# A change to a kernel

A Trainium2 kernel in Tile. Each change is traced through the code before it is run; then its result is given, and at the end why.

## The inputs

The reference program's inputs, by name, type and shape:

~~~text
x: float32 [16, 128, 256]
ctx_2048: float32 [16, 128, 256]
L0_attn_Wq: float32 [256, 2048]
L0_attn_bq: float32 [2048]
L0_attn_Wcmp: float32 [256, 1]
L0_attn_bcmp: float32 [1]
L0_attn_Wk: float32 [256, 128]
L0_attn_bk: float32 [128]
L0_attn_Wv: float32 [256, 128]
L0_attn_bv: float32 [128]
L0_attn_Wlk: float32 [256, 2048]
L0_attn_blk: float32 [2048]
L0_attn_Wlv: float32 [256, 2048]
L0_attn_blv: float32 [2048]
L0_attn_qn_w: float32 [128]
L0_attn_kn_w: float32 [128]
L0_attn_Wo: float32 [2048, 256]
L0_attn_bo: float32 [256]
L0_xattn_Wq: float32 [256, 256]
L0_xattn_bq: float32 [256]
L0_xattn_Wkv: float32 [256, 512]
L0_xattn_bkv: float32 [512]
L0_xattn_Wp: float32 [256, 256]
L0_xattn_bp: float32 [256]
L0_ffn_w_gate_up: float32 [2048, 256]
L0_ffn_w_down: float32 [256, 1024]
L1_attn_Wq: float32 [256, 256]
L1_attn_Wk: float32 [256, 256]
L1_attn_Wv: float32 [256, 256]
L1_attn_Wo: float32 [256, 256]
L1_xattn_context_lens: int32 [1]
L1_xattn_Wq: float32 [256, 256]
L1_xattn_bq: float32 [256]
L1_xattn_gq: float32 [256]
L1_xattn_Wk: float32 [256, 256]
L1_xattn_bk: float32 [256]
L1_xattn_gk: float32 [256]
L1_xattn_Wv: float32 [256, 256]
L1_xattn_bv: float32 [256]
L1_xattn_Wk_img: float32 [256, 256]
L1_xattn_bk_img: float32 [256]
L1_xattn_gk_img: float32 [256]
L1_xattn_Wv_img: float32 [256, 256]
L1_xattn_bv_img: float32 [256]
L1_xattn_Wo: float32 [256, 256]
L1_xattn_bo: float32 [256]
L1_ffn_gate_w: float32 [16, 256]
L1_ffn_w1: float32 [16, 352, 256]
L1_ffn_w2: float32 [16, 256, 176]
L1_ffn_shared_w1: float32 [704, 256]
L1_ffn_shared_w2: float32 [256, 352]
~~~

## The kernel

This version passes the check below. Parts that the changes do not touch are left out, as marked.

~~~python
import math
from contextlib import ExitStack
import numpy as np
import concourse.bass as bass
import concourse.tile as tile
from concourse import mybir
from concourse._compat import with_exitstack
from concourse.masks import make_identity
F32 = mybir.dt.float32
BF16 = mybir.dt.bfloat16
U8 = mybir.dt.uint8
U16 = mybir.dt.uint16
# ... lines 13 to 15 left out
PSUM = bass.MemoryType.PSUM
P = 128
HID = 256
NB = 16
NT = NB * P
NG = 4
G = 512
# ... lines 23 to 30 left out
def decoder(ctx: ExitStack, tc: tile.TileContext, w: dict, out: bass.AP):
    nc = tc.nc
    const = ctx.enter_context(tc.tile_pool(name="const", bufs=1))
# ... lines 34 to 38 left out
    xs = [const.tile([P, HID], F32, name=f"x{t}") for t in range(NB)]
# ... lines 40 to 55 left out
    def load_w(pool, name, engine=None):
# ... lines 57 to 59 left out
        (engine or nc.sync).dma_start(out=t, in_=ap.rearrange("(k p) n -> p k n", p=P))
# ... lines 61 to 67 left out
    def rsqrt(dst, src, scale, eps):
        nc.scalar.activation(dst, src, AF.Ln, bias=eps, scale=scale)
        nc.scalar.activation(dst, dst, AF.Exp, scale=-0.5)
    def norm(g, last=False):
        mv = stat.tile([P, 4, 2], F32, tag="ln_mv", name="ln_mv")
        for i in range(4):
            st = stat.tile([P, 6], F32, tag="ln_st", name="ln_st")
            nc.vector.bn_stats(out=st, in_=xs[4 * g + i])
# ... lines 76 to 78 left out
        for i in range(4):
            t = 4 * g + i
            nc.vector.tensor_scalar(
                xs[t], xs[t], mv[:, i, 0:1], rstd[:, i : i + 1], ALU.subtract, ALU.mult
            )
            if last:
                nc.sync.dma_start(out=out[t * P : (t + 1) * P, :], in_=xs[t])
    def norm_T(g, k, psum, tag):
        pt = psum.tile([P, 4, P], F32, tag=tag, name="ln_pt")
        for i in range(4):
            nc.tensor.transpose(pt[:, i, :], xs[4 * g + i][:, k * P : (k + 1) * P], ident)
        nc.scalar.copy(xT[g][:, k, :], pt.rearrange("p a b -> p (a b)"))
    pair_mv = {}
    def norm_pair_stats(t):
        if t % 2 == 0:
            pair_mv[t // 2] = stat.tile([P, 2, 2], F32, tag="np_mv", name="np_mv")
        st = stat.tile([P, 6], F32, tag="ln_st", name="ln_st")
        nc.vector.bn_stats(out=st, in_=xs[t])
        nc.vector.bn_aggr(out=pair_mv[t // 2][:, t % 2, :], in_=st)
    def norm_pair(q):
        mv = pair_mv.pop(q)
        rstd = stat.tile([P, 2], F32, tag="np_rstd", name="np_rstd")
        nc.gpsimd.tensor_scalar(rstd, mv[:, :, 1], 1.0, 1e-5, ALU.mult, ALU.add)
        nc.gpsimd.tensor_tensor(rstd, rstd, mhalf, ALU.pow)
        shift = stat.tile([P, 2], F32, tag="np_shift", name="np_shift")
        nc.gpsimd.tensor_scalar(shift, mv[:, :, 0], -1.0, 0.0, ALU.mult, ALU.add)
        nc.gpsimd.tensor_tensor(shift, shift, rstd, ALU.mult)
        for i in range(2):
            x = xs[2 * q + i]
            nc.gpsimd.tensor_scalar(x, x, rstd[:, i : i + 1], shift[:, i : i + 1], ALU.mult, ALU.add)
    def norm_pair_T(q, psum, tag):
        pt = psum.tile([P, 2, 2, P], F32, tag=tag, name="ln_pt")
        for k in range(2):
            for i in range(2):
                nc.tensor.transpose(pt[:, k, i, :], xs[2 * q + i][:, k * P : (k + 1) * P], ident)
        return pt
    def norm_pair_xT(q, pt):
        at = slice((q % 2) * 2 * P, (q % 2) * 2 * P + 2 * P)
# ... lines 117 to 122 left out
    NH, D = 16, 128
    NC4 = P // 4
    NK = NC4 + P
    with ExitStack() as ph:
        pool = ph.enter_context(tc.tile_pool(name="l0a", bufs=1))
        wk = ph.enter_context(tc.tile_pool(name="l0a_k", bufs=2))
        ps = ph.enter_context(tc.tile_pool(name="l0a_ps", bufs=2, space=PSUM))
        wcmp = pool.tile([P, 2, 1], F32, name="wcmp")
        nc.sync.dma_start(out=wcmp, in_=w["L0_attn_Wcmp"].rearrange("(k p) n -> p k n", p=P))
        rope_t = pool.tile([P, 4, 32], F32, name="rope_t")
        nc.sync.dma_start(out=rope_t, in_=w["rope"])
        bcmp = load_row(pool, w["L0_attn_bcmp"], "bcmp")
        bk_c = load_row(pool, w["L0_attn_bk"], "bk_c")
        bv_c = load_row(pool, w["L0_attn_bv"], "bv_c")
        qn = load_row(pool, w["L0_attn_qn_w"], "qn")
        kn = load_row(pool, w["L0_attn_kn_w"], "kn")
        wts, bias = {}, {}
        for hg in range(4):
            cols = slice(hg * G, (hg + 1) * G)
            for nm in ("Wlk", "Wq", "Wlv"):
                t = wts[nm, hg] = pool.tile([P, 2, G], F32, name=f"{nm}_{hg}")
                nc.sync.dma_start(
                    out=t, in_=w[f"L0_attn_{nm}"].rearrange("(k p) n -> p k n", p=P)[:, :, cols]
                )
            for nm in ("blk", "bq"):
                bias[nm, hg] = load_row(pool, w[f"L0_attn_{nm}"][cols], f"{nm}_{hg}")
            if hg == 0:
                wk_c = load_w(pool, "L0_attn_Wk")
                wv_c = load_w(pool, "L0_attn_Wv")
            t = wts["Wo", hg] = pool.tile([P, 4, HID], F32, name=f"Wo_{hg}")
            nc.sync.dma_start(out=t, in_=w["L0_attn_Wo"][cols, :].rearrange("(h p) n -> p h n", p=P))
        blv = pool.tile([P, NH], F32, name="blv")
        nc.gpsimd.dma_start(out=blv, in_=w["L0_attn_blv"].rearrange("(h p) -> p h", p=P))
        bo = load_row(pool, w["L0_attn_bo"], "bo0")
        for t in range(NB):
            nc.sync.dma_start(out=xs[t], in_=w["x"][t * P : (t + 1) * P, :])
        mask = pool.tile([P, 2, NK], BF16, name="mask")
        nc.gpsimd.memset(mask, 0.0)
        for h in range(2):
            for cols, base, step in ((slice(0, NC4), -3, -4), (slice(NC4, NK), 0, -1)):
                nc.gpsimd.affine_select(
                    out=mask[:, h, cols],
                    in_=mask[:, h, cols],
                    compare_op=ALU.is_ge,
                    fill=NEG,
                    base=base,
                    pattern=[[step, cols.stop - cols.start]],
                    channel_multiplier=1,
                )
        gains = pool.tile([P, 64], F32, name="gains")
        nc.vector.tensor_tensor(gains, qn[:, 64:128], kn[:, 64:128], ALU.mult)
        def rope_tables(gain, at, scale, name):
            a = pool.tile([P, 2, 32], F32, name=f"{name}_a")
            b = pool.tile([P, 2, 32], F32, name=f"{name}_b")
            cos, sin = rope_t[:, at, :], rope_t[:, at + 1, :]
            for o, s, wt, k in (
                (a[:, 0, :], cos, gain[:, 0:32], scale),
                (a[:, 1, :], sin, gain[:, 0:32], scale),
                (b[:, 0, :], sin, gain[:, 32:64], -scale),
                (b[:, 1, :], cos, gain[:, 32:64], scale),
            ):
                nc.vector.scalar_tensor_tensor(o, s, k, wt, ALU.mult, ALU.mult)
            return a, b
        nc.vector.tensor_scalar_mul(gains, gains, 1.0 / math.sqrt(D))
        rope_q = rope_tables(qn, 0, 1.0, "rq")
        rope_k = rope_tables(kn, 0, 1.0 / math.sqrt(D), "rk")
        rope_c = rope_tables(kn, 2, 1.0 / math.sqrt(D), "rc")
        def rope(dst, y, tables):
            a, b = tables
            nh = y.shape[1]
            ta = wk.tile([P, 4, 2, 32], F32, tag="rope_a", name="rope_a")
            tb = wk.tile([P, 4, 2, 32], F32, tag="rope_b", name="rope_b")
            ta, tb = ta[:, :nh], tb[:, :nh]
            nc.vector.tensor_tensor(ta, bc(y[:, :, 0:32], 2, 2), bc(a, 1, nh), ALU.mult)
            nc.gpsimd.tensor_tensor(tb, bc(y[:, :, 32:64], 2, 2), bc(b, 1, nh), ALU.mult)
            nc.vector.tensor_tensor(
                dst[:, :, 0:64],
                ta.rearrange("p h a b -> p h (a b)"),
                tb.rearrange("p h a b -> p h (a b)"),
                ALU.add,
            )
        entT = pool.tile([P, 2, NB * NC4], F32, name="entT")
        ckT = pool.tile([P, NB * NC4], F32, name="ckT")
        wcmp_b = pool.tile([P, 2, P], F32, name="wcmp_b")
        nc.vector.tensor_copy(wcmp_b, wcmp.to_broadcast([P, 2, P]))
# ... lines 208 to 213 stand in the diff
                nc.tensor.matmul(
                    pl.rearrange("p c r -> p (c r)"), lhsT=wcmp_b[:, k, :], rhs=xT[g][:, k, :], start=k == 0, stop=k == 1
                )
            lg = wk.tile([P, P, 4], F32, tag="big0", name="lg", bufs=1)
            nc.vector.tensor_scalar(lg, pl, bcmp, None, ALU.add)
            return lg
        def entry_weights(lg):
            mx = wk.tile([P, P], F32, tag="mx0", name="mx0", bufs=1)
            nc.vector.tensor_reduce(mx, lg, AX.X, ALU.max)
            nc.vector.tensor_tensor(lg, lg, bc(mx, 2, 4), ALU.subtract)
            nc.scalar.activation(lg, lg, AF.Exp)
            nc.vector.tensor_reduce(mx, lg, AX.X, ALU.add)
            nc.vector.reciprocal(mx, mx)
            nc.vector.tensor_tensor(lg, lg, bc(mx, 2, 4), ALU.mult)
        def entry_sums(g, lg, k):
            we = wk.tile([P, P, 4], F32, tag="big1", name="we", bufs=1)
            nc.gpsimd.tensor_tensor(we, lg, xT[g][:, k, :].rearrange("p (c r) -> p c r", r=4), ALU.mult)
            nc.vector.tensor_reduce(entT[:, k, g * P : (g + 1) * P], we, AX.X, ALU.add)
        def entry_keys(g):
            pk = ps.tile([P, D], F32, tag="proj", name="pk")
            for k in range(2):
                nc.tensor.matmul(
                    pk, lhsT=entT[:, k, g * P : (g + 1) * P], rhs=wk_c[:, k, :], start=k == 0, stop=k == 1
                )
            ck = wk.tile([P, 1, D], F32, tag="ck", name="ck", bufs=1)
            nc.vector.tensor_tensor(ck[:, 0, :], pk, bk_c, ALU.add)
            sq = wk.tile([P, D], F32, tag="cksq", name="cksq", bufs=1)
            ss = stat.tile([P, 1], F32, tag="ckss", name="ckss")
            nc.scalar.activation(sq, ck[:, 0, :], AF.Square, accum_out=ss)
            rs = stat.tile([P, 1], F32, tag="ckrs", name="ckrs")
            rsqrt(rs, ss, 1.0 / D, eps6)
            nc.vector.tensor_scalar(ck, ck, rs, None, ALU.mult)
            rope(ck, ck, rope_c)
            nc.vector.tensor_tensor(ck[:, 0, 64:128], ck[:, 0, 64:128], gains, ALU.mult)
            return ck
        def entry_keysT(g, ck):
            pt = ps.tile([P, P], F32, tag="tp", name="pt0")
            nc.tensor.transpose(pt, ck[:, 0, :], ident)
            nc.scalar.copy(ckT[:, g * P : (g + 1) * P], pt)
        def entry_values(b):
            pv = ps.tile([P, D], F32, tag="tp", name="pv0")
            for k in range(2):
                ent = wk.tile([P, 4, NC4], F32, tag="ent", name="ent")
                nc.gpsimd.tensor_copy(ent, bc(entT[:, k, b * NC4 : (b + 1) * NC4], 1, 4))
                nc.tensor.matmul(
                    pv, lhsT=ent.rearrange("p a b -> p (a b)"), rhs=wv_c[:, k, :], start=k == 0, stop=k == 1
                )
            for h in range(4):
                r = slice(NC4 * h, NC4 * h + NC4)
                nc.vector.tensor_tensor(cvz[b % 3][r, h, :], pv[r], bv_c[r], ALU.add)
        def project(b, hg, nm):
            pp = ps.tile([P, 4, D], F32, tag="proj", name="proj")
            for k in range(2):
                nc.tensor.matmul(
                    pp.rearrange("p h d -> p (h d)"), lhsT=xTt(b, k), rhs=wts[nm, hg][:, k, :], start=k == 0, stop=k == 1
                )
            return pp
        def normed(b, hg, st, nm, bn, n):
            pp = project(b, hg, nm)
            t = st[nm] = wk.tile([P, 4, D], F32, tag=f"raw_{nm}", name=f"raw_{nm}")
            nc.vector.tensor_tensor(t, pp, bias[bn, hg].rearrange("p (h d) -> p h d", h=4), ALU.add)
            sq = wk.tile([P, 4, D], F32, tag="sq", name="sq")
            nc.scalar.activation(sq, t, AF.Square)
            nc.vector.tensor_reduce(st["ss"][:, n, :], sq, AX.X, ALU.add)
            rope(t, t, (rope_k, rope_q)[n])
            if n == 0:
                nc.gpsimd.tensor_tensor(t[:, :, 64:128], t[:, :, 64:128], bc(gains, 1, 4), ALU.mult)
        def norms(st):
            rs = st["rs"] = stat.tile([P, 2, 4], F32, tag="rms_rs", name="rms_rs")
            rsqrt(rs, st["ss"], 1.0 / D, eps6)
            nc.gpsimd.tensor_tensor(st["Wlk"], st["Wlk"], bc(rs[:, 0, :], 2, D), ALU.mult)
        def values(b, hg, st):
            pp = project(b, hg, "Wlv")
            t = st["Wlv"] = wk.tile([P, 4, D], F32, tag="raw_Wlv", name="raw_Wlv", bufs=3)
            nc.scalar.copy(t, pp)
        def transposed(b, st):
            kT = st["kT"] = wk.tile([P, 4, NK], F32, tag="kT", name="kT")
            nc.gpsimd.tensor_copy(kT[:, :, 0:NC4], bc(ckT[:, b * NC4 : (b + 1) * NC4], 1, 4))
            qT = st["qT"] = wk.tile([P, 4, P], F32, tag="qT", name="qT")
            for nm, dst in (("Wlk", kT[:, :, NC4:NK]), ("Wq", qT)):
                pt = ps.tile([P, 4, P], F32, tag="tp", name="tp_qk")
                for h in range(4):
                    nc.tensor.transpose(pt[:, h, :], st[nm][:, h, :], ident)
                nc.scalar.copy(dst, pt)
        def scores(st):
            sc = ps.tile([P, 2, G], F32, tag="sc", name="sc", bufs=1)
            for j in range(2):
                nc.tensor.matmul(
                    sc[:, j, 0 : 2 * NK], lhsT=ident16, rhs=mask.rearrange("p a b -> p (a b)"), start=True, stop=False
                )
                for h in range(2):
                    nc.tensor.matmul(
                        sc[:, j, h * NK : (h + 1) * NK],
                        lhsT=st["qT"][:, 2 * j + h, :],
                        rhs=st["kT"][:, 2 * j + h, :],
                        start=False,
                        stop=h == 1,
                    )
            by_head = sc[:, :, 0 : 2 * NK].rearrange("p j (h k) -> p j h k", h=2)
            rq = st["rs"][:, 1, :]
            pair = rq.rearrange("p (j h) -> p j h", j=2)
            cs = wk.tile([P, 4, NC4], F32, tag="csc", name="csc")
            nc.vector.tensor_tensor(
                cs.rearrange("p (j h) k -> p j h k", j=2), by_head[:, :, :, 0:NC4], bc(pair, 3, NC4), ALU.mult
            )
            nm = stat.tile([P, 4], F32, tag="lm", name="lm")
            nc.vector.tensor_reduce(
                nm.rearrange("p (j h) -> p j h", j=2), by_head[:, :, :, NC4:NK], AX.X, ALU.max, negate=True
            )
            nc.vector.tensor_tensor(nm, nm, rq, ALU.mult)
            sums = stat.tile([P, 2, 4], F32, tag="sums", name="sums")
            pls = st["pls"] = wk.tile([P, 4, P], F32, tag="pls", name="pls")
            for h in range(4):
                nc.scalar.activation(
                    pls[:, h, :],
                    by_head[:, h // 2, h % 2, NC4:NK],
                    AF.Exp,
                    bias=nm[:, h : h + 1],
                    scale=rq[:, h : h + 1],
                    accum_out=sums[:, 1, h : h + 1],
                )
            t8 = stat.tile([P, 4, 8], F32, tag="t8", name="t8")
            rep = wk.tile([P, 4, NC4], F32, tag="crep", name="crep")
            for h in range(4):
                nc.vector.max(out=t8[:, h, :], in_=cs[:, h, :])
                nc.vector.match_replace(
                    out=rep[:, h, :], in_to_replace=t8[:, h, :], in_values=cs[:, h, :], imm_value=-3e38
                )
            m = stat.tile([P, 4], F32, tag="cm", name="cm")
            nc.vector.tensor_scalar_max(m, t8[:, :, 0], NEG * 1e-15)
            nc.vector.tensor_tensor(cs, cs, bc(m, 2, NC4), ALU.subtract)
            nc.scalar.activation(cs, cs, AF.Exp)
            pcs = st["pcs"] = wk.tile([P, 4, NC4], F32, tag="pcs", name="pcs")
            nc.vector.scalar_tensor_tensor(pcs, rep, -2e38, cs, ALU.is_lt, ALU.mult)
            nc.vector.tensor_reduce(sums[:, 0, :], pcs, AX.X, ALU.add)
            nc.vector.tensor_scalar_max(sums, sums, 1e-9)
            nc.vector.reciprocal(sums, sums)
            nc.gpsimd.tensor_tensor(pls, pls, bc(sums[:, 1, :], 2, P), ALU.mult)
            nc.gpsimd.tensor_tensor(pcs, pcs, bc(sums[:, 0, :], 2, NC4), ALU.mult)
        def weightsT(st):
            pt = ps.tile([P, 4, P], F32, tag="tp", name="tp_p")
            for h in range(4):
                nc.tensor.transpose(pt[:, h, :], st["pls"][:, h, :], ident)
            st["plT"] = wk.tile([P, 4, P], F32, tag="plT", name="plT")
            nc.scalar.copy(st["plT"], pt)
            pt = ps.tile([P, P], F32, tag="tp", name="tp_c")
            nc.tensor.transpose(pt, st["pcs"].rearrange("p h c -> p (h c)"), ident)
# ... lines 361 to 393 stand in the diff
        states, cks = {}, {}
        def at(n):
            return (*steps[n], states[n]) if 0 <= n < len(steps) else None
        with tc.manual_schedule(engines={mybir.EngineType.PE}):
            lgs = {0: entry_logits(0)}
            entry_weights(lgs[0])
            for k in range(2):
                entry_sums(0, lgs[0], k)
            for n in range(len(steps) + 6):
                if n < len(steps):
                    states[n] = {"ss": stat.tile([P, 2, 4], F32, tag="rms_ss", name="rms_ss")}
                new, before, third, fourth = (at(n - i) for i in range(4))
                if new:
                    normed(*new, "Wlk", "blk", 0)
                if fourth:
                    contexts(fourth[0], fourth[2])
                if n == 1:
                    cks[0] = entry_keys(0)
                    normed(*new, "Wq", "bq", 1)
                    norms(new[2])
                    values(*new)
                    entry_keysT(0, cks.pop(0))
                if before:
                    transposed(before[0], before[2])
                if new and n != 1:
                    normed(*new, "Wq", "bq", 1)
                    norms(new[2])
                if fourth:
                    output(*fourth)
                if n == 6:
                    output_bias()
                if before:
                    scores(before[2])
                if third:
                    weightsT(third[2])
                if new and n != 1:
                    values(*new)
                if n % 4 == 1 and n // 4 < NB:
                    entry_values(n // 4)
                g, r = (n + 10) // 16, (n + 10) % 16
                if 1 <= g < NG:
                    if r == 0:
                        lgs[g] = entry_logits(g)
                    elif r == 1:
                        entry_weights(lgs[g])
                    elif r in (2, 3):
                        entry_sums(g, lgs[g], r - 2)
                    elif r == 4:
                        cks[g] = entry_keys(g)
                    elif r == 6:
                        entry_keysT(g, cks.pop(g))
                if n - 5 >= 0 and (n - 5) % 16 == 15:
                    layernorm((n - 5) // 16, ps, "tp")
                states.pop(n - 3, None)
    with ExitStack() as ph:
        pool = ph.enter_context(tc.tile_pool(name="l0x", bufs=1))
        kT = pool.tile([P, 8, NT], BF16, name="kT")
        vq = pool.tile([P, NB, HID], BF16, name="vq")
        sv = pool.tile([P, 2], F32, name="sv")
        rows3 = pool.tile([P, 16, 64], BF16, name="rows3")
        qT = [pool.tile([P, 8, P], BF16, name=f"qT{i}") for i in range(4)]
        def query_proj(t, psum, tag):
            pq = psum.tile([P, 16, 16], F32, tag=tag, name="pq")
            for k in range(2):
                nc.tensor.matmul(
                    pq.rearrange("p h d -> p (h d)"), lhsT=xTt(t, k), rhs=wq[:, k, :], start=k == 0, stop=k == 1
                )
            return pq
        def query_max(t, pq, wk):
            a = wk.tile([P, 16, 16], F32, tag="qa", name="qa", bufs=1)
            nc.vector.tensor_tensor(a, pq, bq.rearrange("p (h d) -> p h d", h=16), ALU.add)
            qs[t] = stat.tile([P, 16], F32, tag="qs", name="qs")
            nc.vector.tensor_reduce(qs[t], a, AX.X, ALU.max, apply_absolute_value=True)
            return a
        def query_scale(t):
            nc.gpsimd.tensor_scalar(qs[t], qs[t], 0.25 / 127.0, 1e-8, ALU.mult, ALU.max)
        def query_inverse(t):
            r = stat.tile([P, 16], F32, tag="qr", name="qr")
            nc.vector.reciprocal(r, qs[t])
            return r
        def query_round(a, r):
            nc.gpsimd.tensor_tensor(a, a, bc(r, 2, 16), ALU.mult)
            nc.gpsimd.tensor_scalar(a, a, 0.25, ROUND, ALU.mult, ALU.add)
            nc.gpsimd.tensor_scalar(
                rows3[:, :, 0:48].rearrange("p h (r d) -> p h r d", r=3), bc(a, 2, 3), 1.0, -ROUND, ALU.mult, ALU.add
# ... lines 479 to 482 left out
        with tc.tile_pool(name="l0x_1", bufs=1) as p1, tc.tile_pool(name="l0x_p0", bufs=2, space=PSUM) as ps0:
# ... lines 484 to 496 left out
            def values_of(g):
                cols = slice(g * G, (g + 1) * G)
                for c in range(2):
                    pv = ps0.tile([P, G], F32, tag="pv", name="pv")
                    for k in range(2):
                        nc.tensor.matmul(
                            pv, lhsT=wkv[:, k, HID + c * P : HID + (c + 1) * P], rhs=ctxT[:, k, cols], start=k == 0, stop=k == 1
                        )
                    nc.scalar.activation(vT[:, c, cols], pv, AF.Identity, bias=bv[:, c : c + 1])
                nc.vector.tensor_reduce(svs[:, :, g], vT[:, :, cols], AX.X, ALU.max, apply_absolute_value=True)
            def quantise_values():
# ... lines 508 to 511 left out
                for c in range(2):
                    nc.vector.tensor_scalar(vT[:, c], vT[:, c], rv[:, c : c + 1], ROUND, ALU.mult, ALU.add)
# ... lines 514 to 528 left out
            def key_scale(t):
                pk = ps0.tile([P, 16, 16], F32, tag="pk", name="pk")
                for k in range(2):
                    nc.tensor.matmul(
                        pk.rearrange("p h d -> p (h d)"),
                        lhsT=ctxT[:, k, t * P : (t + 1) * P],
                        rhs=wkv[:, k, 0:HID],
# ... lines 536 to 539 left out
                nc.vector.tensor_tensor(a, pk, bkv[:, 0:HID].rearrange("p (h d) -> p h d", h=16), ALU.add)
# ... lines 541 to 547 left out
            def key_round(t):
                nc.vector.tensor_scalar(ka[t], ka[t], ROUND, ROUND, ALU.add, ALU.subtract)
                nc.gpsimd.tensor_tensor(k3[t % 3][:, :, 0, :], ka.pop(t), bc(ksc.pop(t), 2, 16), ALU.mult)
# ... lines 551 to 581 left out
        wp4 = pool.tile([P, 4, HID], F32, name="wp4")
        nc.gpsimd.memset(wp4, 0.0)
        for h in range(16):
            at = slice(16 * (h % 8), 16 * (h % 8) + 16)
# ... lines 586 to 591 left out
        wk = ph.enter_context(tc.tile_pool(name="l0x_k", bufs=2))
        ps = ph.enter_context(tc.tile_pool(name="l0x_ps", bufs=1, space=PSUM))
# ... lines 594 to 598 left out
        def scores(gp, i, u, half, st):
            t = 2 * gp + u
            s = [ps.tile([P, 2, G], F32, tag="s", name="s", bufs=3) for _ in range(2)]
            for c in range(2):
                at = (2 * half + c) * G
                for hh in range(2):
                    r = slice(64 * hh, 64 * hh + 64)
# ... lines 606 to 619 left out
        def exponent(st):
            st["nm"] = stat.tile([P, 2], F32, tag="snl", name="snl")
            nc.scalar.activation(st["nm"], st["mx"][:, 1, :], AF.Identity, bias=ln255, scale=-1.0)
# ... lines 623 to 631 left out
            at = wk.tile([P, 8, P], U16, tag="at", name="at", bufs=4)
# ... lines 633 to 675 left out
        def add_output(t, py):
            nc.vector.tensor_tensor(xs[t], xs[t], py, ALU.add)
# ... lines 678 to 694 left out
        def ffn_gate(q, i, n, tag="misc"):
# ... lines 696 to 698 left out
            at = slice((q % 2) * 2 * P, (q % 2) * 2 * P + 2 * P)
# ... lines 700 to 714 left out
        def ffn_out(q, th, gu):
            pp = ffn_ps.pop(q)
            nc.scalar.activation(th, pp[:, 0], AF.Tanh, scale=0.5)
            nc.scalar.copy(gu, pp)
        def ffn_sigmoid(th):
            nc.scalar.activation(th, th, AF.Copy, bias=0.5, scale=0.5)
# ... lines 721 to 740 left out
        def due(at, engine):
            for f, args in put_off.pop((at, engine), []):
# ... lines 743 to 756 left out
        def divided(gp, at):
            pt = sums_T([rbs.pop((gp, u)) for u in range(2)])
            later(at + 1, "DVE", divide, gp, pt)
        pys = {}
        def put_out(gp, js, at):
            if 0 in js:
                pys[gp] = ps.tile([P, 2, HID], F32, tag="misc", name="py")
# ... lines 764 to 779 left out
        def ffn_put_out(q, js, at, tag="misc"):
# ... lines 781 to 836 left out
        with tc.manual_schedule(engines=set(ordered)):
            for n in range(len(steps) + 9):
                now = steps[n] if n < len(steps) else None
                if now is not None:
                    if n % 16 == 0:
                        group(n // 16)
                    if n < NB:
                        nc.gpsimd.tensor_tensor(xs[n], xs[n], bp, ALU.add)
# ... lines 845 to 849 left out
                for part in range(2):
# ... lines 851 to 861 left out
                    for hh in range(2):
                        q = n - 3 if (n - 3) % 2 == 1 else n - 4
                        turn = (2 * (n - q) + part, hh)
                        if 0 <= q < len(steps) and turn in turns:
# ... lines 866 to 870 left out
                            if turn == (9, 1):
                                aTs.pop((gp, i))
                                if i % 4 == 3:
                                    later(
# ... lines 875 to 878 left out
                                        os.pop((gp, i // 4)).rearrange("p h (u q) -> p h u q", u=2),
# ... lines 880 to 908 left out
                states.pop(n - 2, None)
# ... lines 910 to 922 left out
    NE, IE, IS = 16, 176, 352
# ... lines 924 to 926 left out
    rk = ctx.enter_context(tc.tile_pool(name="l1r", bufs=2))
# ... lines 928 to 930 left out
    def moe_load():
# ... lines 932 to 935 left out
        wsd = moe_w["sd"] = moe.tile([P, 3, HID], F32, name="wsd")
        nc.sync.dma_start(out=wsd[:, 0:2, :], in_=w["L1_ffn_shared_w2T"][0 : 2 * P].rearrange("(k p) n -> p k n", p=P))
        nc.sync.dma_start(out=wsd[0 : IS - 2 * P, 2, :], in_=w["L1_ffn_shared_w2T"][2 * P : IS])
    def route(t, psum, tag):
# ... lines 940 to 953 left out
        rep = rk.tile([P, NE + 2], F32, tag="rrep", name="rrep")
        nc.vector.match_replace(out=rep, in_to_replace=t8, in_values=pr, imm_value=-2.0)
        cmb = cmbs[t] = rk.tile([P, NE], F32, tag="cmb", name="cmb")
        nc.vector.scalar_tensor_tensor(cmb, rep[:, 0:NE], -1.5, pr[:, 0:NE], ALU.is_lt, ALU.mult)
    def route_T(t, psum, tag):
        pt = psum.tile([NE, P], F32, tag=tag, name="pt_r")
        nc.tensor.transpose(pt, cmbs.pop(t), ident)
# ... lines 961 to 967 left out
        for at in range(0, P, rows):
# ... lines 969 to 979 left out
    def places(pool, d, name):
        n = 32 // d
        m = pool.tile([P, HID // d, n, d], F32, name=name)
# ... lines 983 to 1042 left out
    def attend_weights(pool, name, d):
        n = 32 // d
        t = pool.tile([P, 2, HID], F32, name=f"z_{name}")
# ... lines 1046 to 1051 left out
    def attend_output(psum, t, oTs, wz):
        py = psum.tile([P, HID], F32, tag="misc", name="py", bufs=1)
        for c, oT in enumerate(oTs):
            nc.tensor.matmul(py, lhsT=oT, rhs=wz[:, c, :], start=c == 0, stop=c == 1)
        nc.vector.tensor_tensor(xs[t], xs[t], py, ALU.add)
# ... lines 1057 to 1062 left out
    def cross_load():
# ... lines 1064 to 1070 left out
        cross_w["bo"] = load_row(xpool, w["L1_xattn_bo"], "bo1")
# ... lines 1072 to 1078 left out
    with ExitStack() as ph:
        pool = ph.enter_context(tc.tile_pool(name="l1a", bufs=1))
        wk = ph.enter_context(tc.tile_pool(name="l1a_k", bufs=2))
        ps = ph.enter_context(tc.tile_pool(name="l1a_ps", bufs=1, space=PSUM))
# ... lines 1083 to 1097 left out
        def project_a(g, n, c):
# ... lines 1099 to 1104 left out
            nc.scalar.activation(t, pp, AF.Copy, scale=1.0 / math.sqrt(D1) if n == 0 else 1.0)
        def values_a(t):
            pp = ps.tile([P, HID], F32, tag="misc", name="proj_v")
            for k in range(2):
                nc.tensor.matmul(pp, lhsT=xTt(t, k), rhs=wv[:, k, :], start=k == 0, stop=k == 1)
            v = wk.tile([P, HID], F32, tag="v", name="v")
            nc.scalar.copy(v, pp)
            vs[t] = wk.tile([P, HID // D1, 4, D1], F32, tag="vz", name="vz", bufs=3)
# ... lines 1113 to 1115 left out
        with tc.manual_schedule(engines={mybir.EngineType.PE}):
# ... lines 1117 to 1120 left out
            for n in range(len(steps) + 16):
# ... lines 1122 to 1126 left out
                if n < len(steps):
                    t, c, e = steps[n]
                    cols = slice((t % 4) * P, (t % 4 + 1) * P)
                    if e == 0:
                        kzs[c] = masked_keys(wk, qkT[t // 4, 1, c][:, cols], own1)
                    blocks = [slice(32 * i, 32 * i + 32) for i in (2 * e, 2 * e + 1)]
# ... lines 1133 to 1135 left out
                if 0 <= n - 3 < len(steps):
                    t, c, e = steps[n - 3]
                    if e == 1:
                        attend_context([prTs.pop(n - 4), prTs.pop(n - 3)], vs[t], ones1, o2[:, c], 16 * c)
                        oTs[t, c] = attend_divide(wk, o2[:, c])
                if 0 <= n - 2 < len(steps):
                    prTs[n - 2] = attend_transpose(wk, ps, prs.pop(n - 2))
# ... lines 1143 to 1147 left out
                elif r == 3 and 0 <= t - 1 < NB:
                    attend_output(ps, t - 1, [oTs.pop((t - 1, c)) for c in range(2)], wz)
# ... lines 1150 to 1153 left out
    with ExitStack() as ph:
        moe_late = ctx.enter_context(tc.tile_pool(name="l1d", bufs=1))
        moe_w["d"] = load_w(moe_late, "L1_ffn_w2T")
        wk = ph.enter_context(tc.tile_pool(name="l1x_k", bufs=2))
        ps = ph.enter_context(tc.tile_pool(name="l1x_ps", bufs=1, space=PSUM))
        for t in range(NB):
            nc.gpsimd.tensor_tensor(xs[t], xs[t], cross_w["bo"], ALU.add)
# ... lines 1161 to 1166 left out
        def normed(t, n, tag="misc", bufs=1):
            bias, gain = cross_w["rows"][n]
            pp = ps.tile([P, HID], F32, tag=tag, name="proj", bufs=bufs)
            for k in range(2):
                nc.tensor.matmul(pp, lhsT=lhs(t, n)(k), rhs=cross_w["qk"][n][:, k, :], start=k == 0, stop=k == 1)
            a = flat[t, n] = wk.tile([P, HID], F32, tag=f"na{n}", name=f"na{n}", bufs=3)
            nc.vector.tensor_tensor(a, pp, bias, ALU.add)
            sq = wk.tile([P, HID], F32, tag="nsq", name="nsq")
# ... lines 1175 to 1177 left out
            rsqrt(rs, ss, 1.0 / HID, eps6)
            nc.vector.scalar_tensor_tensor(a, a, rs, gain, ALU.mult, ALU.mult)
        def normedT(t, n):
            a = flat.pop((t, n))
# ... lines 1182 to 1189 left out
        def values_x(t, tag="misc", bufs=1):
            pp = ps.tile([P, HID], F32, tag=tag, name="proj_v", bufs=bufs)
            for k in range(2):
                nc.tensor.matmul(pp, lhsT=ctxt[t][:, k, :], rhs=cross_w["v"][:, k, :], start=k == 0, stop=k == 1)
            v = wk.tile([P, HID], F32, tag="v", name="v")
            nc.vector.tensor_tensor(v, pp, cross_w["bv"], ALU.add)
            vs[t] = wk.tile([P, HID // D2, 2, D2], F32, tag="vz", name="vz", bufs=5)
# ... lines 1197 to 1199 left out
        with tc.manual_schedule(engines={mybir.EngineType.PE}):
# ... lines 1201 to 1208 left out
            for n in range(len(steps) + 14):
                if n < len(steps):
# ... lines 1211 to 1213 left out
                    blocks = [slice(64 * b, 64 * b + 64) for b in range(2)]
                    prs[n] = attend_scores(wk, ps, cols[t, 0][:, c, :], kzs.pop((t, c)), blocks, None)
# ... lines 1216 to 1218 left out
                if r == 1 and 0 <= t - 2 < NB:
                    attend_output(ps, t - 2, [oTs.pop((t - 2, c)) for c in range(2)], cross_w["z"])
                    if (t - 2) % 4 == 3:
                        norm((t - 2) // 4)
                if 0 <= n - 3 < len(steps):
                    u, c = steps[n - 3]
                    attend_context([prTs.pop(n - 3)], vs[u], cross_w["ones"], o2[:, c], 8 * c)
                    oTs[u, c] = attend_divide(wk, o2[:, c])
                if 0 <= n - 2 < len(steps):
                    prTs[n - 2] = attend_transpose(wk, ps, prs.pop(n - 2))
# ... lines 1229 to 1242 left out
    with ExitStack() as ph:
        wk = ph.enter_context(tc.tile_pool(name="l1f_k", bufs=2))
        ps = ph.enter_context(tc.tile_pool(name="l1f_ps", bufs=2, space=PSUM))
# ... lines 1246 to 1267 left out
        for g in range(NG):
# ... lines 1269 to 1274 left out
            for i in range(NI):
                at = slice(i * P, (i + 1) * P)
# ... lines 1277 to 1284 left out
            for i4 in range(4):
                t = 4 * g + i4
                py = ps.tile([P, HID], F32, tag="py", name="py")
# ... lines 1288 to 1291 left out
                nc.vector.tensor_tensor(xs[t], xs[t], py, ALU.add)
# ... lines 1293 to 1305 left out
def kernel(**inputs):
# ... lines 1307 to 1309 left out
    x = a["x"].reshape(NT, HID)
# ... lines 1311 to 1314 left out
    arrays["ctxT"] = a["ctx_2048"].reshape(NT, HID).T
    arrays["L0_xattn_bv2"] = a["L0_xattn_bkv"][HID:].reshape(2, P).T
    arrays["L0_ffn_gu"] = a["L0_ffn_w_gate_up"].T
    arrays["L0_ffn_d"] = a["L0_ffn_w_down"].T
    for n in ("Wq", "Wk", "Wv", "Wo"):
# ... lines 1320 to 1322 left out
    arrays["L1_ffn_w1g"] = w1[:, :half].reshape(-1, HID).T
    arrays["L1_ffn_w1u"] = w1[:, half:].reshape(-1, HID).T
    arrays["L1_ffn_w2T"] = a["L1_ffn_w2"].transpose(0, 2, 1).reshape(-1, HID)
# ... lines 1326 to 1334 left out
    out = nc.dram_tensor("out", (NT, HID), F32, kind="ExternalOutput").ap()
# ... lines 1336 to 1338 left out
    return r.results[0]["out"].reshape(NB, P, HID)
~~~

## The check

Each version is built for the chip and then run in the instruction-level simulator with its race detector on. The run must end, and the outputs must be finite and agree with the reference within bounds. A version can fail by a data race, a semaphore race, a deadlock, NaN or inf, wrong values, a read of memory that it has not written, or a refusal by the build. The simulator fills memory that was never written with NaN and refuses most reads of bytes that still belong to an earlier tile. Tile gives a tile its slot at its first write; tiles of one tag take their slots in the order in which the code first writes them, while other ready work may be reordered; a deadlock over slots is found when the kernel is built. The race detector takes semaphore waits and drains, with what follows from them, as order. Queue order serves between TensorE's matmuls and transposes, except in the row-tile case below; on another engine it does not order a compute instruction's write after an earlier compute instruction's read, whatever the distance. It also counts as data races, when nothing orders them, two engines on one PSUM bank and 32-partition quadrant, reads included; two matmuls from different row tiles of one tiling mode into one bank and quadrant; and two Pool instructions in which different Q7 cores both read or both write the same 16 partitions, the cores being counted from each operand's start partition. A wait on an engine's compute instruction covers its earlier compute instructions. Most reads of SBUF or PSUM bytes last written under another tensor's name are refused, padding included.

## Change 1, to the kernel above

~~~diff
--- before.py
+++ after.py
@@ -208,6 +208,8 @@
         cvz = [pool.tile([P, 4, D], F32, name=f"cvz{n}") for n in range(3)]
         for t in cvz:
             nc.gpsimd.memset(t, 0.0)
+        acc = ps.tile([P, 2, 2, 2, P], F32, name="acc", bufs=1)
+        pm, po = acc[:, :, 0], acc[:, 1, 1].rearrange("p j q -> p (j q)")
         def entry_logits(g):
             pl = ps.tile([P, NC4 * 4, 4], F32, tag="proj", name="pl")
             for k in range(2):
@@ -361,33 +363,31 @@
             st["pcT"] = wk.tile([P, P], F32, tag="pcT", name="pcT")
             nc.vector.tensor_copy(st["pcT"], pt)
         def contexts(b, st):
-            pm = ps.tile([P, 4, P], F32, tag="pm", name="pm", bufs=1)
-            for h in range(4):
-                nc.tensor.matmul(pm[:, h, :], lhsT=st["Wlv"][:, h, :], rhs=st["plT"][:, h, :], start=True, stop=False)
-                nc.tensor.matmul(pm[:, h, :], lhsT=cvz[b % 3][:, h, :], rhs=st["pcT"], start=False, stop=True)
+            for j in range(2):
+                heads = (j, 2 + j)
+                for h in heads:
+                    nc.tensor.matmul(pm[:, h // 2, j], lhsT=st["Wlv"][:, h, :], rhs=st["plT"][:, h, :], start=True, stop=False)
+                for h in heads:
+                    r = slice(64 * (h // 2), 64 * (h // 2) + 64)
+                    nc.tensor.matmul(pm[:, h // 2, j], lhsT=cvz[b % 3][r, h, :], rhs=st["pcT"][r, :], start=False, stop=True)
             st["mT"] = wk.tile([P, 4, P], F32, tag="mT", name="mT")
-            nc.scalar.activation(st["mT"], pm, AF.Copy, scale=0.5)
-        outs = {}
+            nc.scalar.activation(st["mT"].rearrange("p (b j) q -> p b j q", b=2), pm, AF.Copy, scale=0.5)
         def output(b, hg, st):
-            if hg == 0:
-                outs[b] = ps.tile([P, HID], F32, tag="po", name="po", bufs=1)
             for h in range(4):
                 nc.tensor.matmul(
-                    outs[b],
+                    po,
                     lhsT=st["mT"][:, h, :],
                     rhs=wts["Wo", hg][:, h, :],
-                    start=hg == 0 and h == 0,
-                    stop=hg == 3 and h == 3,
-                )
-            if hg == 3:
-                nc.vector.tensor_tensor(xs[b], xs[b], outs.pop(b), ALU.add)
+                    start=h == 0,
+                    stop=h == 3,
+                )
+            nc.vector.tensor_tensor(xs[b], xs[b], po, ALU.add)
         def output_bias():
-            pb = ps.tile([P, HID], F32, tag="po", name="pb", bufs=1)
             for h in range(NH):
                 rep = wk.tile([P, P], F32, tag="blv_b", name="blv_b")
                 nc.gpsimd.tensor_copy(rep, blv[:, h : h + 1].to_broadcast([P, P]))
-                nc.tensor.matmul(pb, lhsT=rep, rhs=wts["Wo", h // 4][:, h % 4, :], start=h == 0, stop=h == NH - 1)
-            nc.vector.scalar_tensor_tensor(bo, pb, 0.5, bo, ALU.mult, ALU.add)
+                nc.tensor.matmul(po, lhsT=rep, rhs=wts["Wo", h // 4][:, h % 4, :], start=h == 0, stop=h == NH - 1)
+            nc.vector.scalar_tensor_tensor(bo, po, 0.5, bo, ALU.mult, ALU.add)
             for t in range(NB):
                 nc.gpsimd.tensor_tensor(xs[t], xs[t], bo, ALU.add)
         steps = [(b, hg) for b in range(NB) for hg in range(4)]
~~~

### Trace

1. The diff, hunk by hunk.
- Hunk 1: a new PSUM tile `acc`, `[P, 2, 2, 2, P]` fp32, `bufs=1`, in pool `ps`; views `pm = acc[:, :, 0]` and `po = acc[:, 1, 1]`.
- Hunk 2, `contexts`: tag `pm` goes; heads run in pairs `(j, 2 + j)` into `pm[:, h // 2, j]`; the `cvz`/`pcT` matmul now contracts over a 64-partition slice `r`; `mT` is read through a rearranged view.
- Hunk 2, `output`: tag `po` and `outs` go; each `(b, hg)` is its own group into `po`, and is added to `xs[b]` at once.
- Hunk 2, `output_bias`: `pb` is replaced by `po`.

2. Layout and space. `acc` holds 2·2·2·128 = 1024 fp32 = 4096 bytes per partition, two banks. Element `acc[:, a, c, j, q]` lies at column 512a + 256c + 128j + q.
- Bank A (a = 0): `pm[:, 0, 0]` columns 0–127, `pm[:, 0, 1]` 128–255, 256–511 unused.
- Bank B (a = 1): `pm[:, 1, 0]` columns 0–127, `pm[:, 1, 1]` 128–255, `po` 256–511.

Banks: `proj` 2, `tp` 2, `sc` 2 (`[P, 2, G]`, `bufs=1`), `acc` 2, total 8, as with `pm` 1 + `po` 1 before. Every matmul output stays inside one bank, and `po` has 256 columns, which equals `HID`. Space fits.

3. Head mapping. Head h goes to `pm[:, h // 2, j]` with j = h % 2 (j = 0: heads 0, 2; j = 1: heads 1, 3). `mT.rearrange("p (b j) q -> p b j q", b=2)` puts `pm[:, b, j]` at `mT[:, 2b + j]`, which is head h again. The activation reads only the `pm` columns, all four written in `contexts` before it.

4. Do the sliced contractions lose terms? `entry_values` writes `cvz[b % 3][r, h, :]` only for `r = slice(32h, 32h + 32)`; the rest stays zero from `memset(t, 0.0)`. Heads 0, 1 need rows 0–63, and `r = slice(0, 64)`. Heads 2, 3 need rows 64–127, and `r = slice(64, 128)`. The dropped rows multiply zeros. Both operands start at the same partition, 0 or 64, which are legal row positions. The products are unchanged.

5. Written-bits inside `contexts`. The Trainium skill's page "PSUM — Partial Sum Buffer" states that a start matmul clears the bits of the whole bank on the quadrants it writes, and that a later matmul overwrites where the bit is clear.
- j = 0: head 0 `start=True` clears bank A and sets columns 0–127. Head 2 `start=True` clears bank B and sets 0–127. The two `start=False` matmuls find their bits set and add.
- j = 1: head 1 clears bank A, head 3 clears bank B. Heads 0 and 2 are finished and their data stays. The adds land on 128–255 with bits set.

One group is open per bank at a time.

6. Does head 2's start break an open group in `po`? Previously the output group spanned four steps. It now runs `start=h == 0, stop=h == 3` within one call, with no `contexts` matmul between in program order under `manual_schedule(engines={PE})`. `output_bias` at n = 6 follows `output(*fourth)` for step 3, and its 16 matmuls also form one uninterrupted group. The four partial sums are added to `xs[b]` one at a time, which gives the same total up to rounding. The `bo` add at n = 6 commutes with them. `layernorm` for group 0 comes at n = 20, after the last output of block 3 (step 15, n = 18). Earlier partial adds change `xs[b]`, while projections read `xT`. Values hold.

7. Cross-engine access to bank B. ScalarE reads `pm` (both banks), PE writes `po`, VectorE reads `po`. All are views of one tile `acc`, and Tile serialises same-bank pairs of two engines within a tensor. At step 0 (n = 3): the `contexts` matmuls, then the ScalarE copy, then the `po` matmuls, which also need `mT`, then the VectorE add. At n = 4, head 2's write to bank B waits on that add. The chain follows program order, so no cycle arises. The removed slot waits of tags `pm` and `po` are replaced by these dependencies.

8. Row tiles. The new matmuls have K = 64, M = 128: row tile T0 (partitions 0–63) for heads 0, 1, and row tile T64 for heads 2, 3. TensorE order for one call:
1. head 0 full, bank A
2. head 2 full, bank B
3. head 0 T0, bank A
4. head 2 T64, bank B
5. head 1 full, bank A
6. head 3 full, bank B
7. head 1 T0, bank A
8. head 3 T64, bank B

The race rule concerns two matmuls from different row tiles of one tiling mode into one bank and quadrant. Bank A receives only T0 in the 64-row mode; bank B receives only T64. The pair that may overlap, 3 and 4 (or 7 and 8), writes different banks. This holds for every step from 0 to 63, since `h // 2` picks both the bank and `r`.

9. Do full and tiled matmuls into one bank race? Pairs 1→3, 3→5, 4→6 and 6→8 share a bank but belong to different tiling modes, 128-row against 64-row, so they fall under queue order between TensorE instructions. The Trainium skill's page "TensorE: Matmul & The Clock Gate" states that matmuls start and end in program order. Matmul 8 and the first `po` matmul are further ordered through the ScalarE copy that produces `mT`. If the detector counted a full matmul as a separate row tile from T64, pairs 2→4 and 4→6 would be flagged; the check's wording restricts the rule to one mode.

10. Could T0 reach physical bank B through another tile? `acc` is written from n = 3 and lives until the phase ends, so both banks are its own. The other printed matmuls of this phase contract over 128 partitions. The body of `layernorm` is left out; it uses tag `tp`.

11. First reads and legality. `po` is first read at n = 3, after four matmuls that cover all 128 partitions and 256 columns under the name `acc`. Columns 256–511 of bank A are never read. `tensor_tensor(xs[b], xs[b], po, ...)` and `scalar_tensor_tensor(bo, po, 0.5, bo, ...)` each take one PSUM input. The activation's operands have three free dimensions. The extra VectorE adds on `xs[b]` are tracked against the GpSimd `bo` add on the same tile.

12. Weighing. Space, values, written-bits and first reads close. The riskiest new access is the 64-row matmul, with two row tiles writing one tile. It is closed by `pm[:, h // 2, j]` together with `r = slice(64 * (h // 2), ...)`, which bind each row tile to its own bank. A residual risk is a reported race between a full and a tiled matmul in bank B. The forecast is a pass.

Verdict before the run: it passes the check (chance of passing: 72 in 100).

### Result

The version passed the check. It also gave the right result on a Trainium2 chip.

## Why change 1 passed

A near version failed with a data race:

~~~text
PsumBankConflict: PSUM bank conflict (core 0): PE WRITE(acc_233) and the earlier PE WRITE(acc_233) both use PSUM bank 0, partitions 0-31, and nothing orders them: the earlier instruction is PE instruction #67 and engine PE is only synchronized with PE instructions through #60. PSUM collision: two Tensor Engine matmuls from different row tiles (stationary operands at SBUF partitions 0 and 64, tiling mode 32x128) write the same PSUM bank quadrant (partitions 0-127 and 0-127) without ordering. The PE array runs different row tiles of one tiling mode concurrently; on trn2 this is NRT error 1004 (PSUM_COLLISION) at 4 or more fp32 columns per matmul and silently wrong sums at 1-2 columns.
[cut]
~~~

From that version to this one:

~~~diff
--- before.py
+++ after.py
@@ -206,5 +206,7 @@
         wcmp_b = pool.tile([P, 2, P], F32, name="wcmp_b")
         nc.vector.tensor_copy(wcmp_b, wcmp.to_broadcast([P, 2, P]))
-        cvs = {}
+        cvz = [pool.tile([P, 4, D], F32, name=f"cvz{n}") for n in range(3)]
+        for t in cvz:
+            nc.gpsimd.memset(t, 0.0)
         acc = ps.tile([P, 2, 2, 2, P], F32, name="acc", bufs=1)
         pm, po = acc[:, :, 0], acc[:, 1, 1].rearrange("p j q -> p (j q)")
@@ -259,6 +261,7 @@
                     pv, lhsT=ent.rearrange("p a b -> p (a b)"), rhs=wv_c[:, k, :], start=k == 0, stop=k == 1
                 )
-            cv = cvs[b] = wk.tile([P, D], F32, tag="cv", name="cv", bufs=3)
-            nc.vector.tensor_tensor(cv, pv, bv_c, ALU.add)
+            for h in range(4):
+                r = slice(NC4 * h, NC4 * h + NC4)
+                nc.vector.tensor_tensor(cvz[b % 3][r, h, :], pv[r], bv_c[r], ALU.add)
         def project(b, hg, nm):
             pp = ps.tile([P, 4, D], F32, tag="proj", name="proj")
@@ -362,12 +365,12 @@
         def contexts(b, st):
             for j in range(2):
-                heads = (2 * j, 2 * j + 1)
+                heads = (j, 2 + j)
                 for h in heads:
-                    nc.tensor.matmul(pm[:, h % 2, j], lhsT=st["Wlv"][:, h, :], rhs=st["plT"][:, h, :], start=True, stop=False)
+                    nc.tensor.matmul(pm[:, h // 2, j], lhsT=st["Wlv"][:, h, :], rhs=st["plT"][:, h, :], start=True, stop=False)
                 for h in heads:
-                    r = slice(NC4 * h, NC4 * h + NC4)
-                    nc.tensor.matmul(pm[:, h % 2, j], lhsT=cvs[b][r, :], rhs=st["pcT"][r, :], start=False, stop=True)
+                    r = slice(64 * (h // 2), 64 * (h // 2) + 64)
+                    nc.tensor.matmul(pm[:, h // 2, j], lhsT=cvz[b % 3][r, h, :], rhs=st["pcT"][r, :], start=False, stop=True)
             st["mT"] = wk.tile([P, 4, P], F32, tag="mT", name="mT")
-            nc.scalar.activation(st["mT"].rearrange("p (j b) q -> p b j q", b=2), pm, AF.Copy, scale=0.5)
+            nc.scalar.activation(st["mT"].rearrange("p (b j) q -> p b j q", b=2), pm, AF.Copy, scale=0.5)
         def output(b, hg, st):
             for h in range(4):
~~~

The most fragile place is the new 64-partition matmul in `contexts`. Matmuls from different row tiles of one tiling mode into one PSUM bank and quadrant count as a race, and queue order does not cover them. The message states this rule, and so does the Trainium skill's page "PSUM — Partial Sum Buffer".

The first free index of `acc` picks the bank, at 512 fp32 each. The output is `pm[:, h // 2, j]` and the rows are `r = slice(64 * (h // 2), 64 * (h // 2) + 64)`. One value picks both, so rows 0–63 write only the first bank and rows 64–127 only the second. The wider slice adds no term: `cvz[b % 3][r, h, :]` is zero outside head h's 32 rows.

The near version used `r = slice(NC4 * h, NC4 * h + NC4)` with `pm[:, h % 2, j]`. Heads 0 and 2, at partitions 0 and 64 in mode 32x128, both wrote `pm[:, 0]`. This matches the message: "stationary operands at SBUF partitions 0 and 64", both writing `acc_233` in PSUM bank 0. It does not name the heads; heads 0 and 2 are the pair that fits. Heads 1 and 3 share the other bank likewise; no run shows that pair.

The trace in hindsight. Step 8 decided it: it listed the eight matmuls of one call and tied each 64-row tile to its own bank through `h // 2`. One phrase of step 1 is false: `mT` is written, not read, through the rearranged view, since `st["mT"].rearrange(...)` is the destination of the activation and `pm` its source. Step 3 has it right, and the forecast does not depend on it. The doubt of steps 9 and 12, a full matmul against a tiled one in a shared bank, is settled for the checker by the pass; the chip run also gave the right result. Step 10 leaned on the left-out body of `layernorm`, and step 6 took from left-out lines (`xTt`) that projections read `xT`.

To carry over. When a change cuts a matmul's contraction to a partition slice, list for each PSUM bank the start partitions of every matmul of that tiling mode that writes it. Two different start partitions on one bank and quadrant need a separate bank or quadrant, a wait or an explicit drain; TensorE queue order does not cover them.
